# A change to a kernel

A Trainium2 kernel in Tile for eight cores. Each change is traced through the code before it is run; then its result is given, and at the end why.

## The inputs

From the reference program:

~~~python
kernel_name = 'mk_decoder_preln_d1_seqx_r4_ddf99a'
~~~

The reference program's inputs, by name, type and shape, before any split over the cores:

~~~text
x: bfloat16 [16, 256, 256]
ctx_1024: bfloat16 [16, 256, 256]
L0_attn_w_qkv: bfloat16 [256, 768]
L0_attn_w_out: bfloat16 [256, 256]
L0_xattn_igate_kernel: bfloat16 [768, 4]
L0_xattn_igate_bias: bfloat16 [4]
L0_xattn_fgate_kernel: bfloat16 [768, 4]
L0_xattn_fgate_bias: bfloat16 [4]
L0_xattn_outnorm_scale: bfloat16 [256]
L0_ffn_centroids: bfloat16 [16, 256]
L0_ffn_expert_biases: bfloat16 [16]
L0_ffn_Wr: bfloat16 [16, 256, 256]
L0_ffn_br: bfloat16 [16, 256]
L0_ffn_Ws: bfloat16 [2, 256, 256]
L0_ffn_bs: bfloat16 [2, 256]
~~~

## The kernel

This version passes the check below. Parts that the changes do not touch are left out, as marked.

~~~python
import ml_dtypes
import numpy as np
import concourse.bass as bass
import concourse.tile as tile
from concourse import mybir
F32 = mybir.dt.float32
BF16 = mybir.dt.bfloat16
ALU = mybir.AluOpType
ACT = mybir.ActivationFunctionType
AX = mybir.AxisListType
P = 128
BIG = 1.0e30
# ... lines 13 to 20 left out
def _tables():
# ... lines 22 to 24 left out
    st = np.repeat(np.sin(freqs), 2, axis=1)
    st[:, 0::2] *= -1.0
    cs = np.tile(np.concatenate([ct.T, st.T], axis=0), (4, 1))
    i = np.arange(128)
    ntri = np.where(i[:, None] <= i[None, :], -1.0, 0.0)
# ... lines 30 to 33 left out
    mtr = np.where(i[None, :] >= i[:, None], 0.0, -BIG)
    hcol = np.zeros((128, 4), np.float32)
    for h in range(4):
        for j in range(2):
            hcol[32 * j + h, h] = 1.0
    cenb = ident - (i[:, None] // 64 == i[None, :] // 64) / 64.0
    ca = np.concatenate([ident, perm], axis=1).astype(ml_dtypes.bfloat16)
    cb = np.concatenate([mnat, mnat, mtr, mtr, cenb, ntri, -np.ones((128, 128)), hcol], axis=1).astype(ml_dtypes.bfloat16)
    return cs.astype(np.float32), nid, ca, cb
def kernel(tc, ins, outs):
    nc = tc.nc
    x, ctx = ins["x"], ins["ctx_1024"]
    wqkv, wout = ins["L0_attn_w_qkv"], ins["L0_attn_w_out"]
    wig, big_, wfg, bfg = (ins["L0_xattn_igate_kernel"], ins["L0_xattn_igate_bias"], ins["L0_xattn_fgate_kernel"], ins["L0_xattn_fgate_bias"])
    osc = ins["L0_xattn_outnorm_scale"]
    cen, eb = ins["L0_ffn_centroids"], ins["L0_ffn_expert_biases"]
    Wr, br, Ws, bs = ins["L0_ffn_Wr"], ins["L0_ffn_br"], ins["L0_ffn_Ws"], ins["L0_ffn_bs"]
    out = outs[0]
    V, S, G, T = nc.vector, nc.scalar, nc.gpsimd, nc.tensor
    cs_np, nid_np, ca_np, cb_np = _tables()
    d_cs = nc.inline_tensor(cs_np, name="c_cs")
# ... lines 55 to 74 stand in the diff
        wq_sb = C.tile([P, 2, 768], BF16, name="wq_sb")
        nc.scalar.dma_start(out=wq_sb[:], in_=wqkv.rearrange("(c p) n -> p c n", p=P))
        ca = C.tile([P, 256], BF16, name="ca")
        nc.sync.dma_start(out=ca[:], in_=d_ca[:])
        S.preload_act_table_set("natural_log_exp_and_others")
        cst = C.tile([P, 256], F32, name="cst")
        nc.sync.dma_start(out=cst[:], in_=d_cs[:])
        nc.sync.dma_start(out=x_sb[:, 2:4, :], in_=xv[:, 2:4, :])
        wr_sb = C.tile([P, 2, 2, 256], BF16, name="wr_sb")
        nc.sync.dma_start(out=wr_sb[:], in_=Wr.rearrange("e (c p) d -> p e c d", p=P))
        ctx_sb = C.tile([P, 4, 256], BF16, name="ctx_sb")
        nc.sync.dma_start(out=ctx_sb[:], in_=ctx.rearrange("b (t p) d -> p (b t) d", p=P))
        cb = C.tile([P, 900], BF16, name="cb")
        nc.sync.dma_start(out=cb[:], in_=d_cb[:])
        wo_sb = C.tile([P, 2, 256], BF16, name="wo_sb")
        nc.sync.dma_start(out=wo_sb[:], in_=wout.rearrange("(c p) n -> p c n", p=P))
        nid4 = C.tile([4, 4], F32, name="nid4")
        nc.sync.dma_start(out=nid4[:], in_=d_nid[:])
        wg_sb = C.tile([P, 6, 2, 4], BF16, name="wg_sb")
        nc.sync.dma_start(out=wg_sb[:, :, 0, :], in_=wfg.rearrange("(c p) n -> p c n", p=P))
        nc.sync.dma_start(out=wg_sb[:, :, 1, :], in_=wig.rearrange("(c p) n -> p c n", p=P))
        gbrow = C.tile([1, 8], BF16, name="gbrow")
        nc.sync.dma_start(out=gbrow[:, 0:4], in_=bfg.rearrange("(o h) -> o h", o=1))
        nc.sync.dma_start(out=gbrow[:, 4:8], in_=big_.rearrange("(o h) -> o h", o=1))
# ... lines 99 to 114 left out
        ntri2, ntri, nones = cb[:, 640:896], cb[:, 640:768], cb[:, 768:896]
# ... lines 116 to 119 left out
        ones_row = C.tile([1, 256], BF16, name="ones_row")
        G.memset(ones_row[:], 1.0)
        half_row = C.tile([2, 128], BF16, name="half_row")
        G.memset(half_row[:], 0.5)
        onesf = C.tile([4, 256], F32, name="onesf")
        G.memset(onesf[:], 1.0)
# ... lines 126 to 128 left out
        ones_col = C.tile([P, 1], BF16, name="ones_col")
        V.memset(ones_col[:], 1.0)
        mrs = []
        for b in range(2):
            mr = C.tile([P, 256], BF16, name=f"mr{b}")
            G.memset(mr[:].bitcast(F32), 0.0)
            mrs.append(mr)
        gb2 = C.tile([1, 2, 8], BF16, name="gb2")
        junk = C.tile([P, 512], BF16, name="junk")
        V.memset(junk[:].bitcast(F32), 0.0)
        def warm(n, cols=512):
            pw = mm_tile([P, 512])
# ... lines 141 to 148 left out
        for t in range(4):
            m = C.tile([P, 8], F32, name=f"m2f{t}")
            G.memset(m[:], 3.0e38)
            m2f.append(m)
        def rstd_of(src_tiles, n, tag):
            mv = W.tile([P, n, 2], F32, name=f"mv{tag}", tag=f"mv{tag}")
            sts = []
            for s in src_tiles:
                st = W.tile([P, 6], F32, name="bnst", tag="bnst", bufs=4)
                V.bn_stats(out=st[:], in_=s)
                sts.append(st)
            for i, st in enumerate(sts):
                V.bn_aggr(out=mv[:, i, :], in_=st[:])
            ln = W.tile([P, n], F32, name=f"ln{tag}", tag=f"ln{tag}")
            S.activation(out=ln[:], in_=mv[:, :, 1], func=ACT.Ln, bias=eps[:])
            rs = W.tile([P, n], F32, name=f"rs{tag}", tag=f"rs{tag}")
            S.activation(out=rs[:], in_=ln[:], func=ACT.Exp, scale=-0.5)
# ... lines 166 to 168 left out
        def wprep(e):
            pt = tr_tile([P, 2, 256])
            for dc in range(2):
                for oc in range(2):
                    T.transpose(pt[:, dc, oc * 128 : oc * 128 + 128], wr_sb[:, e, oc, dc * 128 : dc * 128 + 128], ident)
            V.tensor_copy(out=wrt_my[:, e, :, :], in_=pt[:])
            if e == 0:
                return
            with tc.collective(replica_groups=[list(range(8))], shared_outs=[wrt[:]], sems=1) as cc:
                (recv,) = cc.sems
                inc = cc.remote_dma_broadcast_einops(
                    wrt[:], wrt_my[:].rearrange("p e c o -> p (e c o)"), remote_sem=recv, repeat="R p f -> S p R f"
                )
                cc.wait_inc(recv, inc, acquire=[wrt[:]])
        wpad = C.tile([P, 2, 32, 32], BF16, name="wpad")
        wqh = wq_sb[:, :, 0:512].rearrange("p c (h d) -> p c h d", d=16)
        def pad_weights(hs, copy):
            copy(out=wpad[:, :, hs, 0:16], in_=wqh[:, :, hs, :])
            for r in range(2):
                copy(out=wpad[:, :, hs, 16 + r : 32 : 2], in_=wqh[:, :, hs, 1 - r : 16 : 2])
# ... lines 189 to 194 left out
        ctxT = C.tile([P, 2, 512], BF16, name="ctxT")
        wsT = C.tile([P, 2, 256], BF16, name="wsT")
        cenT = C.tile([P, 2, 16], BF16, name="cenT")
        wg8 = C.tile([P, 4, 8], BF16, name="wg8")
        def front_stats(b):
            return rstd_of([x_sb[:, t, :] for t in (2 * b, 2 * b + 1)], 2, "a")
        def normed(src, b, mv_rs):
            mv, rs = mv_rs
            xns = []
            for i in range(2):
                xn = W.tile([P, 256], BF16, name="xn", tag="xn", bufs=4)
                V.tensor_scalar(out=xn[:], in0=src[:, 2 * b + i, :], scalar1=mv[:, i, 0:1], scalar2=rs[:, i : i + 1], op0=ALU.subtract, op1=ALU.mult)
                xns.append(xn)
            return xns
        def front_tr(b, xns, copy):
# ... lines 210 to 213 left out
            copy(out=xnT[:, :, b * 256 : b * 256 + 256], in_=pt[:])
        qcss = [C.tile([P, 4, 256], BF16, name=f"qcs{b}") for b in range(2)]
        def front_qk(b, g2, side):
            csb = cst[:].unsqueeze(1).to_broadcast([P, 2, 256])
            gs = slice(2 * g2, 2 * g2 + 2)
            hb, dst = ((0, qcss[b][:, gs, :]), (16, kT[:, b, gs, :]))[side]
            pp = mm_tile([P, 2, 256])
# ... lines 221 to 230 left out
            V.tensor_tensor(out=dst, in0=pp[:], in1=csb, op=ALU.mult)
        def front_perm(b, g2, copy):
            pr = mm_tile([P, 2, 256])
            for k in range(2):
                T.matmul(pr[:, k, :], lhsT=perm, rhs=qcss[b][:, 2 * g2 + k, :], start=True, stop=True)
            copy(out=qT1[:, b, 2 * g2 : 2 * g2 + 2, :], in_=pr[:])
        def front_v(b):
            pv = mm_tile([P, 2, 256])
# ... lines 239 to 242 left out
            for i in range(2):
                S.copy(out=vaug[:, b, :, i, :, 0:16], in_=pv[:, i, :].rearrange("p (g h d) -> p g h d", g=4, h=4))
        def scores(PA, b, s_):
            g, jp = divmod(s_, 2)
            ps = PA.tile([P, 2, 512], F32, name="sc", tag="sc", bufs=2)
            for jj in range(WARM_S):
                T.matmul(ps[:, jj, 384:512], lhsT=junk[:, 0:128], rhs=junk[:, 0:128], start=True, stop=True)
            for jj in range(2):
                j = 2 * jp + jj
                r = slice(32 * j, 32 * j + 32)
                T.matmul(ps[:, jj, 0:256], lhsT=kT[r, b, g, 0:128], rhs=qT1[r, b, g, :], start=True, stop=True)
                T.matmul(ps[:, jj, 256:384], lhsT=kT[r, b, g, 128:256], rhs=qT1[r, b, g, 128:256], start=True, stop=True)
            return ps
        def probs(ps):
            pT = W.tile([P, 2, 512], BF16, name="pT", tag="pT", bufs=4)
            S.activation(out=pT[:, :, 0:384], in_=ps[:, :, 0:384], func=ACT.Exp, scale=0.25)
# ... lines 259 to 262 left out
        on = C.tile([P, 2, 2, 2, 2, 64], BF16, name="on")
        oaccs = {}
        def pv_step(b, s_, pT):
            if s_ % 4 == 0:
                oaccs[b] = mm_tile([P, 2, 2, 4, 17])
            oacc = oaccs[b]
            g, jp = divmod(s_, 2)
            g2 = g % 2
            for jj in range(2):
                h = 2 * jp + jj
                T.matmul(oacc[:, 0, g2, h, :], lhsT=pT[:, jj, 0:128], rhs=vaug[:, b, g, 0, h, :], start=True, stop=True)
                T.matmul(oacc[:, 1, g2, h, :], lhsT=pT[:, jj, 128:256], rhs=vaug[:, b, g, 0, h, :], start=True, stop=False)
                T.matmul(oacc[:, 1, g2, h, :], lhsT=pT[:, jj, 256:384], rhs=vaug[:, b, g, 1, h, :], start=False, stop=True)
            if s_ % 4 == 3:
                ov = oacc[:].rearrange("p i g h d -> p (i g h) d")
                ri = ria[:, b, s_ // 4, :]
                V.reciprocal(out=ri, in_=ov[:, :, 16])
                V.tensor_tensor(
                    out=on[:, b, s_ // 4].rearrange("p i g (h d) -> p (i g h) d", d=16),
                    in0=ov[:, :, 0:16],
                    in1=ri.unsqueeze(2).to_broadcast([P, 16, 16]),
                    op=ALU.mult,
                )
        oTs = {}
        def out_tr(b, i, copy):
# ... lines 288 to 290 left out
            oTs[b, i] = W.tile([P, 2, 128], BF16, name="oT", tag="oT", bufs=4)
            copy(out=oTs[b, i][:], in_=pt[:])
        def out_proj(b, i):
            t = 2 * b + i
            pa = mm_tile([P, 256])
# ... lines 296 to 298 left out
        def redo(b):
# ... lines 300 to 302 left out
            onr = W.tile([P, 2, 2, 2, 64], BF16, name="onr", tag="onr", bufs=1)
            of = onr[:].rearrange("p c g i f -> p (c g i f)")
            with tc.For_i(0, 4, 1) as ig:
                qc = W.tile([P, 256], BF16, name="qc", tag="qc", bufs=1)
                V.tensor_copy(out=qc[:], in_=qf[:, bass.ds(ig * 256 + b * 1024, 256)])
                kc = W.tile([P, 256], BF16, name="kc", tag="kc", bufs=1)
                V.tensor_copy(out=kc[:], in_=kf[:, bass.ds(ig * 256 + b * 1024, 256)])
                va = W.tile([P, 2, 4, 17], BF16, name="va", tag="va", bufs=1)
                V.tensor_copy(out=va[:].rearrange("p i h d -> p (i h d)"), in_=vf[:, bass.ds(ig * 136 + b * 544, 136)])
                bk = mm_tile([P, 512])
                oacc = bk[:, 256:392].rearrange("p (i h d) -> p i h d", i=2, h=4)
                for h in range(4):
                    r = slice(32 * h, 32 * h + 32)
                    sn = W.tile([P, 512], F32, name="sn", tag="sn", bufs=1)
# ... lines 317 to 322 left out
                    nm = W.tile([P, 2], F32, name="nmr", tag="nmr", bufs=1)
                    V.tensor_reduce(out=nm[:, 0:1], in_=sn[:, 0:128], axis=AX.X, op=ALU.max, negate=True)
                    V.tensor_reduce(out=nm[:, 1:2], in_=sn[:, 128:384], axis=AX.X, op=ALU.max, negate=True)
                    V.tensor_scalar(out=nm[:], in0=nm[:], scalar1=0.25, scalar2=None, op0=ALU.mult)
                    pb = W.tile([P, 384], BF16, name="pb", tag="pb", bufs=1)
                    S.activation(out=pb[:, 0:128], in_=sn[:, 0:128], func=ACT.Exp, scale=0.25, bias=nm[:, 0:1])
                    S.activation(out=pb[:, 128:384], in_=sn[:, 128:384], func=ACT.Exp, scale=0.25, bias=nm[:, 1:2])
                    pt = tr_tile([P, 384])
                    for k in range(3):
                        T.transpose(pt[:, 128 * k : 128 * k + 128], pb[:, 128 * k : 128 * k + 128], ident)
                    pT = W.tile([P, 384], BF16, name="pTr", tag="pTr", bufs=1)
                    V.tensor_copy(out=pT[:], in_=pt[:])
                    v0, v1 = va[:, 0, h, :], va[:, 1, h, :]
                    T.matmul(oacc[:, 0, h, :], lhsT=pT[:, 0:128], rhs=v0, start=True, stop=True)
                    T.matmul(oacc[:, 1, h, :], lhsT=pT[:, 128:256], rhs=v0, start=True, stop=False)
                    T.matmul(oacc[:, 1, h, :], lhsT=pT[:, 256:384], rhs=v1, start=False, stop=True)
                ov = oacc.rearrange("p i h d -> p (i h) d")
                ri = W.tile([P, 8], F32, name="rir", tag="rir", bufs=1)
                V.reciprocal(out=ri[:], in_=ov[:, :, 16])
                V.tensor_tensor(
                    out=of[:, bass.ds(ig * 128, 128)].rearrange("p (h d) -> p h d", d=16),
                    in0=ov[:, :, 0:16],
                    in1=ri[:].unsqueeze(2).to_broadcast([P, 8, 16]),
                    op=ALU.mult,
                )
            for c in range(2):
                V.tensor_copy(out=on[:, b, c], in_=onr[:, c].rearrange("p g i f -> p i g f"))
            for i in range(2):
                out_tr(b, i, V.tensor_copy)
                out_proj(b, i)
            mlstm_tr(b, normed(x1, b, mlstm_stats(b)))
# ... lines 354 to 361 stand in the diff
            mx = W.tile([P, 2], BF16, name="mx", tag="mx")
            rr = ria[:, b].rearrange("p c h -> p (c h)")
            V.tensor_reduce(out=mx[:, 0:1], in_=rr, axis=AX.X, op=ALU.max)
            V.tensor_reduce(out=mx[:, 1:2], in_=rr, axis=AX.X, op=ALU.min)
            pm = tr_tile([1, 2, 128])
            for k in range(2):
                T.transpose(pm[:, k, :], mx[:, k : k + 1], ident)
            m2 = W.tile([1, 2], F32, name="m2", tag="m2")
            V.tensor_reduce(out=m2[:, 0:1], in_=pm[:, 0, :], axis=AX.X, op=ALU.max)
            V.tensor_reduce(out=m2[:, 1:2], in_=pm[:, 1, :], axis=AX.X, op=ALU.min)
            lo = W.tile([1, 1], F32, name="lo", tag="lo")
            V.tensor_scalar(out=lo[:], in0=m2[:, 1:2], scalar1=1e-25, scalar2=None, op0=ALU.is_lt)
            fl = W.tile([1, 1], mybir.dt.int32, name="fl", tag="fl")
            V.scalar_tensor_tensor(out=fl[:], in0=m2[:, 0:1], scalar=1e15, in1=lo[:], op0=ALU.is_gt, op1=ALU.max)
            return fl
        def prep_ctxT(b):
            pt = tr_tile([P, 2, 256])
            for i in range(2):
                for c in range(2):
                    T.transpose(pt[:, c, i * 128 : i * 128 + 128], ctx_sb[:, 2 * b + i, c * 128 : c * 128 + 128], ident)
            V.tensor_copy(out=ctxT[:, :, b * 256 : b * 256 + 256], in_=pt[:])
        def prep_vc(b, copy):
            pv = mm_tile([P, 2, 256])
            for i in range(2):
                for c in range(2):
                    tk = slice((2 * b + i) * 128, (2 * b + i) * 128 + 128)
                    T.matmul(pv[:, i, c * 128 : c * 128 + 128], lhsT=ctxT[:, c, tk], rhs=cenb, start=True, stop=True)
            copy(out=vc[:, 2 * b : 2 * b + 2, :, :], in_=pv[:].rearrange("p i (h d) -> p i h d", d=64))
        def prep_gw():
            wgv = wg_sb[:].rearrange("p c g h -> p c (g h)")
            G.tensor_scalar(out=wg8[:, 0:2], in0=wgv[:, 0:2], scalar1=8.0, scalar2=None, op0=ALU.mult)
            G.tensor_tensor(out=wg8[:, 2:4], in0=wgv[:, 2:4], in1=wgv[:, 4:6], op=ALU.add)
            G.tensor_copy(out=gb2[:], in_=gbrow[:].unsqueeze(1).to_broadcast([1, 2, 8]))
            G.tensor_tensor(out=wsm[:], in0=ws_sb[:, 0], in1=ws_sb[:, 1], op=ALU.add)
        wsm = C.tile([P, 2, 256], BF16, name="wsm")
        def prep_b():
            po = mm_tile([P, 256])
            T.matmul(po[:], lhsT=ones_row[:, 0:128], rhs=osc_row[:], start=True, stop=True)
            V.tensor_copy(out=oscb[:], in_=po[:])
            pt = tr_tile([P, 2, 256])
            for dc in range(2):
                for oc in range(2):
                    T.transpose(pt[:, dc, oc * 128 : oc * 128 + 128], wsm[:, oc, dc * 128 : dc * 128 + 128], ident)
            V.tensor_scalar(out=wsT[:], in0=pt[:], scalar1=0.5, scalar2=None, op0=ALU.mult)
            pt = tr_tile([P, 2, 16])
            for c in range(2):
                T.transpose(pt[:, c, :], cen_sb[:, c * 128 : c * 128 + 128], ident[0:16, 0:16])
            V.tensor_copy(out=cenT[:], in_=pt[:])
        qTs = [C.tile([P, 2, 256], BF16, name=f"mq{b}") for b in range(2)]
        def mlstm_stats(b):
            return rstd_of([x1[:, t, :] for t in (2 * b, 2 * b + 1)], 2, "b")
        def mlstm_tr(b, xns, dve=False):
            pt = tr_tile([P, 2, 256])
            for i in range(2):
                for c in range(2):
                    T.transpose(pt[:, c, i * 128 : i * 128 + 128], xns[i][:, c * 128 : c * 128 + 128], ident)
            if dve:
                V.tensor_scalar(out=qTs[b][:], in0=pt[:], scalar1=0.125, scalar2=None, op0=ALU.mult)
# ... lines 420 to 437 stand in the diff
            for i in range(2):
# ... lines 439 to 445 stand in the diff
            S.activation(out=ex[:], in_=fp, func=ACT.Abs)
            S.activation(out=ex[:], in_=ex[:], func=ACT.Exp, scale=-1.0)
            S.activation(out=ex[:], in_=ex[:], func=ACT.Ln, bias=one_c[:])
            V.scalar_tensor_tensor(out=lf[:], in0=fp, scalar=0.0, in1=ex[:], op0=ALU.min, op1=ALU.subtract)
            lfh = W.tile([P, 2, 4], BF16, name="lfh", tag="lfh")
            lfl = W.tile([P, 2, 4], BF16, name="lfl", tag="lfl")
            V.tensor_copy(out=lfh[:], in_=lf[:])
            V.tensor_tensor(out=lfl[:], in0=lf[:], in1=lfh[:], op=ALU.subtract)
            ai = W.tile([P, 2, 4], F32, name="ai", tag="ai")
            V.tensor_copy(out=ai[:], in_=pf[:, :, 4:8])
# ... lines 456 to 480 stand in the diff
            for i in range(2):
                gt["cs_mm", b](pcs[:, 1, i, :], i, False)
                T.matmul(pcs[:, 1, i, :], lhsT=M[:, i * 128 : i * 128 + 128], rhs=nid4[:], start=False, stop=True, skip_group_check=True)
            et = W.tile([P, 2, 4], F32, name="et", tag="et")
            S.activation(out=et[:], in_=pcs[:, 1], func=ACT.Exp)
# ... lines 486 to 504 stand in the diff
            S.activation(out=D[:, 0:256], in_=pd[:, 0:256], func=ACT.Exp, bias=at[:, 0, h : h + 1])
            S.activation(out=D[:, 256:384], in_=pd[:, 256:384], func=ACT.Exp, bias=at[:, 1, h : h + 1])
            dg = D[:].rearrange("p (a m) -> p a m", a=2)[:, :, 0:128]
            G.affine_select(out=dg, in_=dg, pattern=[[0, 2], [1, 128]], compare_op=ALU.is_ge, fill=0.0, base=0, channel_multiplier=-1)
            cm = W.tile([P, 384], BF16, name="cm", tag="cm", bufs=4)
            V.tensor_tensor(out=cm[:], in0=qks[:, hb, :], in1=D[:, 0:384], op=ALU.mult)
            return cm
# ... lines 512 to 526 stand in the diff
            et = gt["et", b]
            dn = gt["pcs", b][:, 2]
            sq = W.tile([P, 2, 4, 64], F32, name="sq", tag="sq")
            ss = W.tile([P, 2, 4], F32, name="ss", tag="ss")
            for i in range(2):
                S.activation(out=sq[:, i], in_=cv[:, i], func=ACT.Square)
            den = W.tile([P, 2, 4], F32, name="den", tag="den")
            V.scalar_tensor_tensor(out=den[:], in0=dn, scalar=-1.0, in1=et[:], op0=ALU.mult, op1=ALU.max)
            V.tensor_tensor(out=den[:], in0=den[:], in1=dn, op=ALU.max)
            V.tensor_scalar(out=den[:], in0=den[:], scalar1=1e-6, scalar2=None, op0=ALU.add)
            r = W.tile([P, 2, 4], F32, name="r", tag="r")
            V.reciprocal(out=r[:], in_=den[:])
            for i in range(2):
                V.tensor_reduce(out=ss[:, i], in_=sq[:, i], axis=AX.X, op=ALU.add)
            V.tensor_tensor(out=ss[:], in0=ss[:], in1=r[:], op=ALU.mult)
            V.tensor_tensor(out=ss[:], in0=ss[:], in1=r[:], op=ALU.mult)
            S.activation(out=ss[:], in_=ss[:], func=ACT.Ln, scale=1.0 / 64, bias=eps[:])
            S.activation(out=ss[:], in_=ss[:], func=ACT.Exp, scale=-0.5)
            V.tensor_tensor(out=r[:], in0=r[:], in1=ss[:], op=ALU.mult)
            nm = W.tile([P, 2, 4, 64], BF16, name="nm", tag="nm")
            for i, t in enumerate(Ts):
                V.tensor_tensor(out=nm[:, i], in0=cv[:, i], in1=r[:, i].unsqueeze(2).to_broadcast([P, 4, 64]), op=ALU.mult)
                nv = nm[:, i].rearrange("p h d -> p (h d)")
                V.tensor_tensor(out=nv, in0=nv, in1=oscb[:], op=ALU.mult)
# ... lines 551 to 553 left out
        ms = {}
        def moe_u(t):
            mv, rs = rstd_of([x2[:, t, :]], 1, "c")
            ub = W.tile([P, 256], BF16, name="ub", tag="ub")
            V.tensor_scalar(out=ub[:], in0=x2[:, t, :], scalar1=mv[:, 0, 0:1], scalar2=rs[:], op0=ALU.subtract, op1=ALU.mult)
            s1 = W.tile([P, 2], F32, name="s1", tag="s1")
            G.tensor_scalar(out=s1[:, 0:1], in0=rs[:], scalar1=1.0, scalar2=None, op0=ALU.add)
            G.tensor_tensor(out=s1[:, 1:2], in0=rs[:], in1=mv[:, 0, 0:1], op=ALU.mult)
            xu = W.tile([P, 256], F32, name="xu", tag="xu")
            G.tensor_scalar(out=xu[:], in0=x2[:, t, :], scalar1=s1[:, 0:1], scalar2=s1[:, 1:2], op0=ALU.mult, op1=ALU.subtract)
# ... lines 564 to 567 left out
            S.copy(out=uT[:], in_=pt[:])
            ms[t] = [uT, xu]
        def moe_route(t):
            uT, _ = ms[t]
            g4 = g4s[t]
            pr = mm_tile([P, 16])
            for c in range(2):
                T.matmul(pr[:], lhsT=uT[:, c, :], rhs=cenT[:, c, :], start=c == 0, stop=False)
            T.matmul(pr[:], lhsT=ones_row[:, 0:128], rhs=eb_sb[:], start=False, stop=True)
            sc = W.tile([P, 16], F32, name="scr", tag="scr")
            V.tensor_copy(out=sc[:], in_=pr[:])
            m8 = W.tile([P, 8], F32, name="m8", tag="m8")
            V.max(out=m8[:], in_=sc[:])
            nmx = W.tile([P, 1], F32, name="nmx", tag="nmx")
            V.tensor_scalar(out=nmx[:], in0=m8[:, 0:1], scalar1=-1.0, scalar2=None, op0=ALU.mult)
            e = W.tile([P, 16], F32, name="e", tag="e")
            es = W.tile([P, 1], F32, name="es", tag="es")
            S.activation(out=e[:], in_=sc[:], func=ACT.Exp, bias=nmx[:], accum_out=es[:])
            V.tensor_copy(out=m2f[t][:, 0:2], in_=m8[:, 0:2])
            rep = W.tile([P, 16], F32, name="rep", tag="rep")
            V.match_replace(out=rep[:], in_to_replace=m2f[t][:], in_values=sc[:], imm_value=-3.0e38)
            V.reciprocal(out=es[:], in_=es[:])
            V.scalar_tensor_tensor(out=e[:], in0=rep[:], scalar=-3.0e38, in1=e[:], op0=ALU.is_equal, op1=ALU.mult)
            V.tensor_scalar(out=g4[:, :, 0:16], in0=e[:].unsqueeze(1).to_broadcast([P, 4, 16]), scalar1=es[:], scalar2=None, op0=ALU.mult)
        def moe_gT(t):
            pg = tr_tile([P, 128])
            T.transpose(pg[:], g4s[t][:].rearrange("p a b -> p (a b)"), ident)
            gT = W.tile([P, 128], BF16, name="gT", tag="gT")
            V.tensor_copy(out=gT[:], in_=pg[:])
# ... lines 597 to 610 stand in the diff
                T.matmul(pb[:, e4, :], lhsT=ident[r, e_ : e_ + 1].to_broadcast([32, 128]), rhs=gT[r, :], start=True, stop=True)
            gbc = W.tile([P, 4, 128], BF16, name="gbc", tag="gbc", bufs=4)
            S.copy(out=gbc[:], in_=pb[:])
            gu = W.tile([P, 4, 2, 128], BF16, name="gu", tag="gu", bufs=8)
            V.tensor_tensor(
                out=gu[:],
                in0=uT[:].unsqueeze(1).to_broadcast([P, 4, 2, 128]),
                in1=gbc[:].unsqueeze(2).to_broadcast([P, 4, 2, 128]),
                op=ALU.mult,
            )
            ms[t][4][k] = gu
        def moe_mm(t, k):
            po, gu = ms[t][3], ms[t][4][k]
            for e4 in range(4):
                e_ = 4 * k + e4
                for c in range(2):
                    off = (e_ % 2) * 512 + c * 256
                    T.matmul(po[:], lhsT=gu[:, e4, c, :], rhs=wrt[:, e_ // 2, off : off + 256], start=False, stop=e_ == 15 and c == 1)
        def moe_out(t):
            xu, po = ms[t][1], ms[t][3]
            V.tensor_tensor(out=osb[:, t, :], in0=po[:], in1=xu[:], op=ALU.add)
        def gather(t):
            with tc.collective(replica_groups=[list(range(8))], shared_outs=[oall[:, t]], sems=1) as cc:
                (recv,) = cc.sems
                inc = cc.remote_dma_broadcast_einops(oall[:, t], osb[:, t, :], remote_sem=recv, repeat="R p f -> S p R f")
# ... lines 636 to 640 left out
        VC = V.tensor_copy
        with tc.manual_schedule(engines={PE, DVE}):
            warm(10)
            st0 = front_stats(0)
            pad_weights(slice(0, 16), VC)
            xn0 = normed(x_sb, 0, st0)
            front_tr(0, xn0, S.copy)
            pad_weights(slice(16, 32), VC)
            warm(3)
            st1 = front_stats(1)
            front_qk(0, 0, 0)
            front_qk(0, 0, 1)
            front_qk(0, 1, 0)
            xn1 = normed(x_sb, 1, st1)
            front_perm(0, 0, S.copy)
            front_qk(0, 1, 1)
            front_v(0)
            front_tr(1, xn1, VC)
            front_perm(0, 1, S.copy)
        prep_gw()
        steps = [(b, s_) for b in range(2) for s_ in range(8)]
        st = {}
        with tc.manual_schedule(engines={PE}):
            with tc.psum_pool(name="psa", bufs=2) as PA:
                extra = {
                    0: [lambda: front_qk(1, 0, 0)],
                    1: [lambda: front_qk(1, 0, 1)],
                    2: [lambda: front_v(1)],
                    3: [lambda: front_qk(1, 1, 0)],
                    4: [lambda: front_qk(1, 1, 1)],
# ... lines 671 to 683 stand in the diff
                for k, sb in enumerate(steps):
                    pTs.append(probs(pend[k]))
                    if k + 2 < 16:
# ... lines 687 to 761 stand in the diff
                    if t + 1 < 4:
                        moe_base(t + 1)
                        if t + 2 < 4:
                            moe_u(t + 2)
                        moe_mm(t + 1, 0)
                        if t + 2 < 4:
                            moe_route(t + 2)
                        moe_mm(t + 1, 1)
                        if t + 2 < 4:
                            moe_gT(t + 2)
~~~

## The check

Each version is built for the chip and then run in the instruction-level simulator with its race detector on. The run must end, and the outputs must be finite and agree with the reference within bounds. A version can fail by a data race, a semaphore race, a deadlock, NaN or inf, wrong values, a read of memory that it has not written, or a refusal by the build. The simulator fills memory that was never written with NaN and refuses most reads of bytes that still belong to an earlier tile. Tile gives a tile its slot at its first write; tiles of one tag take their slots in the order in which the code first writes them, while other ready work may be reordered; a deadlock over slots is found when the kernel is built.

## Change 1, to the kernel above

~~~diff
--- before.py
+++ after.py
@@ -55,20 +55,26 @@
     d_nid = nc.inline_tensor(nid_np, name="c_nid")
     d_ca = nc.inline_tensor(ca_np, name="c_ca")
     d_cb = nc.inline_tensor(cb_np, name="c_cb")
-    with tc.sbuf_pool(name="cst", bufs=1) as C, tc.sbuf_pool(name="wk", bufs=2) as W, tc.psum_pool(name="ps", bufs=4) as PS:
+    with tc.sbuf_pool(name="cst", bufs=1) as C, tc.sbuf_pool(name="wk", bufs=2) as W, tc.psum_pool(name="ps", bufs=3) as PS:
         fixed = {}
         def view(ap, shape):
             n = int(np.prod(shape[1:]))
             ap = ap[:, 0:n]
             return ap if len(shape) == 2 else ap.rearrange("p (a f) -> p a f", a=shape[1])
+        rg = {"n": 0, "pool": None}
+        def ring(shape, dt, name):
+            rg["n"] += 1
+            if rg["pool"] is not None and rg["n"] % 4 == 0:
+                return rg["pool"].tile(shape, dt, name=name, tag="h", bufs=1)
+            return PS.tile(shape, dt, name=name, tag="g", bufs=3)
         def tr_tile(shape, dt=BF16):
             if "tr" in fixed:
                 return view(fixed["tr"], shape)
-            return PS.tile(shape, dt, name="tr", tag="g", bufs=4)
+            return ring(shape, dt, "tr")
         def mm_tile(shape):
             if "mm" in fixed:
                 return view(fixed["mm"], shape)
-            return PS.tile(shape, F32, name="mm", tag="g", bufs=4)
+            return ring(shape, F32, "mm")
         x_sb = C.tile([P, 4, 256], BF16, name="x_sb")
         xv = x.rearrange("b (t p) d -> p (b t) d", p=P)
         nc.sync.dma_start(out=x_sb[:, 0:2, :], in_=xv[:, 0:2, :])
@@ -354,8 +360,8 @@
         def redo_if_unsafe(b, fl):
             flag = nc.values_load(fl[0:1, 0:1], skip_runtime_bounds_check_because="the flag is a comparison result, 0 or 1")
             with tc.If(flag != 0, preferred_fallthrough_block=False):
-                fixed["mm"] = PS.tile([P, 512], F32, name="mm", tag="g", bufs=4)
-                fixed["tr"] = PS.tile([P, 512], BF16, name="tr", tag="g", bufs=4)
+                fixed["mm"] = PS.tile([P, 512], F32, name="mm", tag="g", bufs=3)
+                fixed["tr"] = PS.tile([P, 512], BF16, name="tr", tag="g", bufs=3)
                 redo(b)
                 fixed.clear()
         def unsafe_flag(b):
@@ -420,18 +426,20 @@
             else:
                 S.mul(out=qTs[b][:], in_=pt[:], mul=0.125)
         gt = {}
-        def gates_ctx(PB, b):
+        def gates_ctx(pool, b):
             o = b * 256
-            pf = PB.tile([P, 2, 8], F32, name="pf", tag="h", bufs=4)
-            prow = PB.tile([4, 256], F32, name="prow", tag="h", bufs=4)
-            T.matmul(pf[:].rearrange("p i k -> p (i k)"), lhsT=ones_row[:, 0:128], rhs=gb2[:].rearrange("p i k -> p (i k)"), start=True, stop=False, skip_group_check=True)
+            gp = pool.tile([P, 512], F32, name="gp", tag=f"gp{b}", bufs=1)
+            prow = gp[0:4, 0:256]
+            pf = gp[:, 256:272].rearrange("p (i k) -> p i k", i=2)
+            pcs = gp[:, 272:296].rearrange("p (a i h) -> p a i h", a=3, i=2)
+            T.matmul(gp[:, 256:272], lhsT=ones_row[:, 0:128], rhs=gb2[:].rearrange("p i k -> p (i k)"), start=True, stop=False, skip_group_check=True)
             for i in range(2):
                 for c in range(2):
                     T.matmul(pf[:, i, :], lhsT=ctxT[:, c, o + i * 128 : o + i * 128 + 128], rhs=wg8[:, 2 + c, :], start=False, stop=False, skip_group_check=True)
-            T.matmul(prow[:], lhsT=gbrow[:, 4:8], rhs=ones_row[:], start=True, stop=False, skip_group_check=True)
-            for c in range(2):
-                T.matmul(prow[:], lhsT=wg8[:, 2 + c, 4:8], rhs=ctxT[:, c, o : o + 256], start=False, stop=False, skip_group_check=True)
-            gt["pf", b], gt["prow", b] = pf, prow
+            T.matmul(prow, lhsT=gbrow[:, 4:8], rhs=ones_row[:], start=False, stop=False, skip_group_check=True)
+            for c in range(2):
+                T.matmul(prow, lhsT=wg8[:, 2 + c, 4:8], rhs=ctxT[:, c, o : o + 256], start=False, stop=False, skip_group_check=True)
+            gt["pf", b], gt["prow", b], gt["pcs", b] = pf, prow, pcs
         def gates_q(b):
             pf, prow = gt["pf", b], gt["prow", b]
             qT = qTs[b]
@@ -439,7 +447,7 @@
                 for c in range(2):
                     T.matmul(pf[:, i, :], lhsT=qT[:, c, i * 128 : i * 128 + 128], rhs=wg8[:, c, :], start=False, stop=c == 1, skip_group_check=True)
             for c in range(2):
-                T.matmul(prow[:], lhsT=wg8[:, c, 4:8], rhs=qT[:, c, :], start=False, stop=False, skip_group_check=True)
+                T.matmul(prow, lhsT=wg8[:, c, 4:8], rhs=qT[:, c, :], start=False, stop=False, skip_group_check=True)
             lf = W.tile([P, 2, 4], F32, name="lf", tag="lf")
             ex = W.tile([P, 2, 4], F32, name="ex", tag="ex")
             fp = pf[:, :, 0:4]
@@ -456,25 +464,24 @@
             gt["lf", b], gt["ai", b] = (lfh, lfl), ai
         def gates_cs(b):
             prow, lfs = gt["prow", b], gt["lf", b]
-            mr = mrs[b]
-            for tl in lfs:
-                T.matmul(prow[:], lhsT=tl[:, 0, :], rhs=ntri2, start=False, stop=False, skip_group_check=True)
-                T.matmul(prow[:, 128:256], lhsT=tl[:, 1, :], rhs=ntri, start=False, stop=tl is lfs[1], skip_group_check=True)
-            M = W.tile([4, 256], F32, name="M", tag="M")
-            V.tensor_tensor_scan(out=M[:], data0=onesf[:], data1=prow[:], initial=-3.0e38, op0=ALU.mult, op1=ALU.max)
-            V.tensor_scalar(out=mr[0:4], in0=M[:], scalar1=-1.0, scalar2=None, op0=ALU.mult)
-            V.scalar_tensor_tensor(out=mr[32:36], in0=M[:], scalar=-1.0, in1=mr[0:4], op0=ALU.mult, op1=ALU.subtract)
-            pcs = mm_tile([P, 3, 2, 4])
+            mr, pcs = mrs[b], gt["pcs", b]
             def cs_mm(dst, i, last):
                 todo = [(ntri, 0)] if i == 0 else [(nones, 0), (ntri, 1)]
                 todo = [(w, tl[:, ii, :]) for tl in lfs for w, ii in todo]
                 for k, (w, rhs) in enumerate(todo):
-                    T.matmul(dst, lhsT=w, rhs=rhs, start=k == 0, stop=last and k == len(todo) - 1, skip_group_check=True)
+                    T.matmul(dst, lhsT=w, rhs=rhs, start=False, stop=last and k == len(todo) - 1, skip_group_check=True)
+            for tl in lfs:
+                T.matmul(prow, lhsT=tl[:, 0, :], rhs=ntri2, start=False, stop=False, skip_group_check=True)
+                T.matmul(prow[:, 128:256], lhsT=tl[:, 1, :], rhs=ntri, start=False, stop=tl is lfs[1], skip_group_check=True)
             for i in range(2):
                 cs_mm(pcs[:, 0, i, :], i, True)
+            M = W.tile([4, 256], F32, name="M", tag="M")
+            V.tensor_tensor_scan(out=M[:], data0=onesf[:], data1=prow, initial=-3.0e38, op0=ALU.mult, op1=ALU.max)
+            V.tensor_scalar(out=mr[0:4], in0=M[:], scalar1=-1.0, scalar2=None, op0=ALU.mult)
+            V.scalar_tensor_tensor(out=mr[32:36], in0=M[:], scalar=-1.0, in1=mr[0:4], op0=ALU.mult, op1=ALU.subtract)
             at = W.tile([P, 2, 4], F32, name="at", tag="at")
             V.tensor_tensor(out=at[:], in0=gt["ai", b][:], in1=pcs[:, 0], op=ALU.add)
-            gt["pcs", b], gt["at", b], gt["M", b] = pcs, at, M
+            gt["at", b], gt["M", b] = at, M
             gt["cs_mm", b] = cs_mm
         def gates_e(b):
             pcs, M = gt["pcs", b], gt["M", b]
@@ -486,19 +493,19 @@
             gt["et", b] = et
         cvs = {}
         qks = C.tile([P, 8, 384], BF16, name="qks")
-        def qk_raw(PB, b, h, copy):
+        def qk_raw(b, h, copy):
             o = b * 256
             qT = qTs[b]
             r = slice(64 * (h % 2), 64 * (h % 2) + 64)
             hp = h // 2
-            pk = PB.tile([P, 384], F32, name="pk", tag="h", bufs=4)
+            pk = mm_tile([P, 384])
             T.matmul(pk[:, 0:256], lhsT=ctxT[r, hp, o : o + 128], rhs=qT[r, hp, :], start=True, stop=True)
             T.matmul(pk[:, 256:384], lhsT=ctxT[r, hp, o + 128 : o + 256], rhs=qT[r, hp, 128:256], start=True, stop=True)
             copy(out=qks[:, 4 * b + h, :], in_=pk[:])
-        def decay(PB, b, h):
+        def decay(b, h):
             hb = 4 * b + h
             at, mr = gt["at", b], mrs[b]
-            pd = PB.tile([P, 384], F32, name="pd", tag="h", bufs=4)
+            pd = mm_tile([P, 384])
             T.matmul(pd[:, 0:256], lhsT=hcol[:, h : h + 1].to_broadcast([P, 128]), rhs=mr[:], start=True, stop=True)
             T.matmul(pd[:, 256:384], lhsT=hcol[:, h : h + 1].to_broadcast([P, 128]), rhs=mr[:, 128:256], start=True, stop=True)
             D = W.tile([P, 512], BF16, name="D", tag="D", bufs=4)
@@ -512,15 +519,15 @@
         def values(b, h, cm):
             t0, t1_ = 2 * b, 2 * b + 1
             if h == 0:
-                cvs[b] = mm_tile([P, 2, 4, 64])
+                cvs[b] = rg["pool"].tile([P, 2, 4, 64], F32, name="cv", tag="cv", bufs=2)
             cv = cvs[b]
             dn = gt["pcs", b][:, 2]
             T.matmul(cv[:, 0, h, :], lhsT=cm[:, 0:128], rhs=vc[:, t0, h, :], start=True, stop=True)
-            T.matmul(dn[:, 0, h : h + 1], lhsT=cm[:, 0:128], rhs=ones_col[:], start=True, stop=True)
+            T.matmul(dn[:, 0, h : h + 1], lhsT=cm[:, 0:128], rhs=ones_col[:], start=False, stop=True, skip_group_check=True)
             T.matmul(cv[:, 1, h, :], lhsT=cm[:, 128:256], rhs=vc[:, t0, h, :], start=True, stop=False)
             T.matmul(cv[:, 1, h, :], lhsT=cm[:, 256:384], rhs=vc[:, t1_, h, :], start=False, stop=True)
-            T.matmul(dn[:, 1, h : h + 1], lhsT=cm[:, 128:256], rhs=ones_col[:], start=True, stop=False)
-            T.matmul(dn[:, 1, h : h + 1], lhsT=cm[:, 256:384], rhs=ones_col[:], start=False, stop=True)
+            T.matmul(dn[:, 1, h : h + 1], lhsT=cm[:, 128:256], rhs=ones_col[:], start=False, stop=False, skip_group_check=True)
+            T.matmul(dn[:, 1, h : h + 1], lhsT=cm[:, 256:384], rhs=ones_col[:], start=False, stop=True, skip_group_check=True)
         def mlstm_out(b):
             Ts = (2 * b, 2 * b + 1)
             cv = cvs[b]
@@ -597,14 +604,15 @@
             ms[t] += [gT, None, {}]
         def moe_base(t):
             uT, gT = ms[t][0], ms[t][2]
-            po = ms[t][3] = mm_tile([P, 256])
+            po = ms[t][3] = rg["pool"].tile([P, 256], F32, name="po", tag="cv", bufs=2)
             T.matmul(po[:], lhsT=half_row[:], rhs=bss[:], start=True, stop=False)
             for c in range(2):
                 T.matmul(po[:], lhsT=uT[:, c, :], rhs=wsT[:, c, :], start=False, stop=False)
             T.matmul(po[:], lhsT=gT[0:16, :], rhs=brs[:], start=False, stop=False)
-        def moe_gu(PB, t, k):
+        def moe_gu(t, k):
             uT, gT = ms[t][0], ms[t][2]
-            pb = PB.tile([P, 4, 128], F32, name="pb", tag="h", bufs=4)
+            pool, tag = ((PS, "gp0"), (rg["pool"], "gp1"))[t > 0 and k % 2]
+            pb = pool.tile([P, 4, 128], F32, name="pb", tag=tag, bufs=1)
             r = slice(32 * k, 32 * k + 32)
             for e4 in range(4):
                 e_ = 32 * k + 4 * k + e4
@@ -671,13 +679,13 @@
                     5: [lambda: front_perm(1, 0, VC)],
                     6: [lambda: front_perm(1, 1, VC)],
                     7: [lambda: prep_ctxT(0)],
-                    8: [lambda: prep_ctxT(1)],
+                    8: [],
                     9: [lambda: out_tr(0, 0, VC), lambda: out_tr(0, 1, VC)],
                     10: [lambda: out_proj(0, 0), lambda: out_proj(0, 1), lambda: st.update(x0=normed(x1, 0, mlstm_stats(0)))],
-                    11: [lambda: wprep(0)],
-                    12: [lambda: st.update(f0=unsafe_flag(0))],
-                    13: [lambda: wprep(1)],
-                    14: [lambda: mlstm_tr(0, st["x0"], True), lambda: redo_if_unsafe(0, st["f0"])],
+                    11: [lambda: st.update(f0=unsafe_flag(0))],
+                    12: [lambda: prep_ctxT(1)],
+                    13: [lambda: gates_ctx(PS, 0)],
+                    15: [lambda: mlstm_tr(0, st["x0"], True), lambda: redo_if_unsafe(0, st["f0"]), lambda: gates_q(0)],
                 }
                 pend = [scores(PA, *steps[0]), scores(PA, *steps[1])]
                 pTs = []
@@ -687,75 +695,79 @@
                         pend.append(scores(PA, *steps[k + 2]))
                     if k > 0:
                         pv_step(*steps[k - 1], pTs[k - 1])
+                    if k == 15:
+                        pv_step(*steps[15], pTs[15])
                     for f in extra.get(k, ()):
                         f()
-                pv_step(*steps[15], pTs[15])
-            with tc.psum_pool(name="psb", bufs=4) as PB:
-                gates_ctx(PB, 0)
-                gates_q(0)
+            with tc.psum_pool(name="psb", bufs=1) as PB:
+                rg["pool"] = PB
+                cms = {}
+                qk_raw(0, 0, S.copy)
                 out_tr(1, 0, S.copy)
                 out_tr(1, 1, S.copy)
-                qk_raw(PB, 0, 0, S.copy)
+                qk_raw(0, 1, S.copy)
                 out_proj(1, 0)
                 out_proj(1, 1)
                 x1q = normed(x1, 1, mlstm_stats(1))
                 gates_cs(0)
-                qk_raw(PB, 0, 1, S.copy)
                 fl1 = unsafe_flag(1)
+                qk_raw(0, 2, S.copy)
+                qk_raw(0, 3, S.copy)
                 prep_vc(0, S.copy)
+                gates_ctx(PB, 1)
+                wprep(0)
                 gates_e(0)
-                cms = {}
-                cms[0, 0] = decay(PB, 0, 0)
-                cms[0, 1] = decay(PB, 0, 1)
-                qk_raw(PB, 0, 2, VC)
-                qk_raw(PB, 0, 3, VC)
+                cms[0, 0] = decay(0, 0)
+                cms[0, 1] = decay(0, 1)
                 mlstm_tr(1, x1q)
                 redo_if_unsafe(1, fl1)
-                gates_ctx(PB, 1)
-                cms[0, 2] = decay(PB, 0, 2)
+                gates_q(1)
+                cms[0, 2] = decay(0, 2)
+                cms[0, 3] = decay(0, 3)
+                qk_raw(1, 0, VC)
                 values(0, 0, cms[0, 0])
-                gates_q(1)
-                cms[0, 3] = decay(PB, 0, 3)
                 values(0, 1, cms[0, 1])
-                qk_raw(PB, 1, 0, VC)
+                gates_cs(1)
                 values(0, 2, cms[0, 2])
-                qk_raw(PB, 1, 1, VC)
-                prep_b()
                 values(0, 3, cms[0, 3])
                 mlstm_out(0)
-                gates_cs(1)
-                qk_raw(PB, 1, 2, VC)
-                qk_raw(PB, 1, 3, VC)
+                qk_raw(1, 1, S.copy)
+                prep_b()
+                qk_raw(1, 2, S.copy)
+                qk_raw(1, 3, S.copy)
                 prep_vc(1, S.copy)
+                wprep(1)
                 gates_e(1)
-                cms[1, 0] = decay(PB, 1, 0)
-                cms[1, 1] = decay(PB, 1, 1)
+                cms[1, 0] = decay(1, 0)
+                cms[1, 1] = decay(1, 1)
+                cms[1, 2] = decay(1, 2)
+                cms[1, 3] = decay(1, 3)
                 moe_u(0)
+                values(1, 0, cms[1, 0])
+                values(1, 1, cms[1, 1])
+                moe_route(0)
                 moe_u(1)
-                cms[1, 2] = decay(PB, 1, 2)
-                values(1, 0, cms[1, 0])
-                moe_route(0)
-                cms[1, 3] = decay(PB, 1, 3)
-                values(1, 1, cms[1, 1])
-                moe_route(1)
                 values(1, 2, cms[1, 2])
                 values(1, 3, cms[1, 3])
                 mlstm_out(1)
                 moe_gT(0)
-                for k in range(4):
-                    moe_gu(PB, 0, k)
+                moe_gu(0, 0)
+                moe_gu(0, 1)
+                moe_route(1)
                 moe_base(0)
                 moe_mm(0, 0)
+                moe_gu(0, 2)
+                moe_gu(0, 3)
                 moe_gT(1)
                 moe_mm(0, 1)
                 for t in range(4):
                     if t + 1 < 4:
-                        moe_gu(PB, t + 1, 0)
-                        moe_gu(PB, t + 1, 1)
+                        moe_gu(t + 1, 0)
+                        moe_gu(t + 1, 1)
                     moe_mm(t, 2)
                     if t + 1 < 4:
-                        moe_gu(PB, t + 1, 2)
-                        moe_gu(PB, t + 1, 3)
+                        moe_gu(t + 1, 2)
+                        moe_gu(t + 1, 3)
                     moe_mm(t, 3)
                     moe_out(t)
                     gather(t)
~~~

### Trace

**Step 1. The hunks.**
- Pools: `PS` goes to `bufs=3`. A new `ring` counts calls, and once `rg["pool"]` is set it sends every fourth tile to tag `h` with one slot.
- `redo_if_unsafe`: its two fixed tiles use tag `g` with 3 slots.
- `gates_ctx`: `pf`, `prow` and `pcs` become views of one bank `gp`, tags `gp0` and `gp1`.
- `gates_q`, `gates_cs`: operands follow; the pcs matmuls now use `start=False`, and the M scan moves after them.
- `qk_raw`, `decay`: tiles come from the ring.
- `values`: `cv` gets tag `cv` with 2 slots; the `dn` matmuls use `start=False`.
- `moe_base`: `po` shares tag `cv`. `moe_gu`: `pb` uses `gp0` or `gp1`.
- `extra`: `wprep` leaves; `gates_ctx(PS, 0)` and `gates_q(0)` come in at steps 13 and 15; `mlstm_tr` moves from 14 to 15.
- Main sequence: `pv_step(15)` moves to k=15, and the PB phase is reordered, `prep_b()` and `wprep` included.

**Step 2. Do the PSUM banks fit?** `g` takes 3 and `gp0` takes 1, so PS holds 4. `sc` is `[P, 2, 512]` F32, 4 KiB or 2 banks, times 2 is 4. The PA phase totals 8. PB holds `h` 1, `cv` 2 and `gp1` 1, which is 4, again 8 with PS. The Trainium skill's PSUM page gives 8 banks of 2 KiB. `cv` is 2*4*64 = 512 floats, exactly one bank. The space is exactly used and legal.

**Step 3. Does one bank hold three accumulations correctly?** The only `start=True` is `T.matmul(gp[:, 256:272], lhsT=ones_row[:, 0:128], ...)`, with M=128, so it clears the bits of the whole bank on all four quadrants. The PSUM page states that later groups without the flag overwrite where bits are clear, provided their columns are disjoint.
- `prow` uses columns 0..255, `pf` 256..271, `pcs` 272..295.
- `prow` has M=4 and sets bits on partitions 0-31 of columns 0..255 only, which no other view uses.
- `pcs[:, 0, 0, :]`: the first cs_mm matmul overwrites, the next adds. `pcs[:, 1, i]` does likewise and then adds the `nid4` product.
- `dn[:, 0, h]` gets one overwrite; `dn[:, 1, h]` gets an overwrite and then an add, each h on its own column.

PE is under `manual_schedule(engines={PE})`, so the clearing matmul comes first. Accumulation is right.

**Step 4. Are engines kept off one bank at once?** The DVE scan of `prow`, the ACT read of `pcs[:, 1]` and the PE writes of `dn` now share a bank of one tile. Tile orders same-bank pairs of engines within a tensor. M is read from `prow` after its last write `prow[:, 128:256]`, in code order. No unordered pair appears.

**Step 5. Can slots deadlock?**
- At k=15 `pTs.append(probs(pend[15]))` precedes `pv_step(*steps[15], pTs[15])`, so the operand exists.
- During the score steps `oacc` holds one `g` slot, leaving two for short tiles. Its last step is s_=7 at k=15, before the If takes two `g` slots, so those slots can come free.
- `gp0` holds b=0 from k=13 until `mlstm_out(0)` reads `dn`. Its next user is `moe_gu(0, 0)`, later in code.
- `gp1` holds b=1 until `mlstm_out(1)`. Its next user is `moe_gu(1, 1)`; at t=0 the index `t > 0 and k % 2` is False and picks `gp0` for all four.
- `cv`: cvs[0], cvs[1], then po 0..3. Each po ends at `moe_out(t)`, before `moe_base(t+1)`.
- `cm` has 4 slots: the four of b=0 are consumed by `values(0, *)` before `decay(1, 0)`, and the four of b=1 fit.

No cycle follows from the printed lines.

**Step 6. Do the moved `extra` entries find their data?** `gates_ctx(PS, 0)` at 13 reads `ctxT` columns 0..255, written by `prep_ctxT(0)` at 7, and `wg8`, `gb2` from `prep_gw`, traced earlier. `unsafe_flag(0)` at 11 reads `ria[:, 0]`, complete after `pv_step(steps[7])` at k=8. `gates_q(0)` at 15 follows `mlstm_tr(0, ...)` and the redo, which write `qTs[0]`. `gates_ctx(PB, 1)` needs `prep_ctxT(1)`, at 12. All are written first.

**Step 7. Is `wrt` ready for the experts?** `wprep(0)` fills `wrt_my[:, 0]`. `wprep(1)` fills the rest and broadcasts with `cc.wait_inc(recv, inc, acquire=[wrt[:]])`. Both stand before `moe_mm(0, 0)`, which first reads `wrt`. The move closes there.

**Step 8. Is every product of `prep_b` written before its readers?** It writes three things: `V.tensor_copy(out=oscb[:], in_=po[:])`, `wsT` and `cenT`.
- `cenT` is read in `moe_route(0)` and `wsT` in `moe_base(0)`, both far after the new place.
- `oscb` is read in `mlstm_out`: `V.tensor_tensor(out=nv, in0=nv, in1=oscb[:], op=ALU.mult)`.

The old order was `prep_b()`, `values(0, 3, ...)`, `mlstm_out(0)`. The new order is `values(0, 3, cms[0, 3])`, `mlstm_out(0)`, `qk_raw(1, 1, S.copy)`, `prep_b()`. So the call for b=0, with t=0 and t=1, is traced while no printed line has written `oscb`.

**Step 9. Could Tile's scheduling rescue that read?** Dependencies are tracked by access history as instructions are traced. The DVE multiply is recorded first and the copy into `oscb` second, so the pair becomes a write that waits for an earlier read. Nothing makes the multiply wait for the later copy. Under that edge the read comes first on every schedule. `oscb` belongs to `C` and gets its slot at its first write, so at the multiply it has neither slot nor content.

**Step 10. Could an earlier writer exist?** The declaration of `oscb` is in lines left out, and no printed line but the one in `prep_b` writes it. That copy writes the whole tile from the ones-times-`osc_row` product, which is the visible means of filling it. An earlier fill is not assumed.

**Step 11. Remaining places.** `mlstm_out(1)` follows `prep_b` and reads a filled `oscb`. `moe_route(1)` after `moe_gu(0, 1)` still precedes `moe_gT(1)`. `gu` with 8 slots never needs more than the tiles pending between `moe_gu` and `moe_mm`. These hold.

**Step 12. Weighing.** The bank sharing and the slot plan trace clean. The one fault is certain from the printed order: `mlstm_out(0)` multiplies by `oscb` before `prep_b()` writes it. The first failure should be a refused read of unwritten memory. If the read were let through, NaN fill would carry into `x2` and the outputs, a weaker second candidate. A stall over the slotless tile is third.

Verdict before the run: it reads memory that it has not written, or goes out of bounds (chance of passing: 4 in 100).

### Result

The version read memory that it had not written, or went out of bounds.

~~~text
concourse.bass_interp.WorkerFailure: Worker process crashed during simulation: 1 (exit code 1), 2 (exit code 1), 3 (exit code 1), 4 (exit code 1), 5 (exit code 1), 6 (exit code 1), 7 (exit code 1), 8 (exit code 1)
Worker 1 raised RuntimeError: Attempt to read data for sbuf tensor oscb_187 (id: 51) accessed memory that's uninitialized
(The other workers' errors are in this exception's `raised`, and on stderr.)
~~~

## Trying a fix

Step 8 found this fault. The uninitialized SBUF tensor oscb_187 of the message is the tile `oscb`, read by `mlstm_out(0)` ahead of `prep_b()`. Tracing `mlstm_out(0)` just after `prep_b()` supplies the write and leaves the new order of the printed PE work and ring calls alone.

~~~diff
--- before.py
+++ after.py
@@ -731,7 +731,7 @@
                 values(0, 2, cms[0, 2])
                 values(0, 3, cms[0, 3])
-                mlstm_out(0)
                 qk_raw(1, 1, S.copy)
                 prep_b()
+                mlstm_out(0)
                 qk_raw(1, 2, S.copy)
                 qk_raw(1, 3, S.copy)
~~~

The multiply by `oscb` now follows its copy in the trace, so Tile makes it wait. The printed body of `mlstm_out` takes no PSUM tile and issues no matmul, so ring slots likely stay as they were; `cvs[0]` and `gp0` are still released before `moe_base(0)` and `moe_gu(0, 0)`. What remains is a second fault in the shared bank `gp` that the crash hid, or a fault in the slot plan of the patched order. Chance of passing: 88 in 100.

The patched version passed the check.

The pass confirms that tracing `mlstm_out(0)` after `prep_b()` cures the fault; the patched version was not run on a chip. It gives up the early place of `mlstm_out(0)`, ahead of `qk_raw(1, 1, S.copy)`, and keeps the new place of `prep_b()`. Moving `prep_b()` ahead of `mlstm_out(0)` is another place to mend. The forecast's "likely" on ring slots allowed for the lines of `mlstm_out` left out; the pass shows no slot fault in this order.

## Why change 1 failed

The rule that decides the case is that a read is tied only to writes traced before it; a write traced later waits for the read instead. It comes from how Tile tracks accesses. Before the change, `prep_b()` stood ahead of `values(0, 3, cms[0, 3])` and `mlstm_out(0)`, which protected the multiply. The fault would remain on a chip, though this was not run: the code would scale the first batch's two tiles by whatever bytes lay in that SBUF.

The trace in hindsight. The forecast was right. Step 8 decided it by setting `prep_b()` against `mlstm_out(0)` in the new order; step 9 rightly closed off rescue by the scheduler. Step 10 rested on left-out lines, since the declaration of `oscb` is not printed; the message settles that no earlier write filled it. Step 5 asserted slot behaviour partly through unprinted code such as the rest of `out_tr`; the patched version keeps the same pools and tags, so its passing run settles the slot doubts for its own order. It keeps the shared `gp` bank of steps 3 and 4 as well. Step 12's second and third candidates were alternative symptoms of the same fault, and the message excludes both. Of step 9's remark that at the multiply `oscb` has neither slot nor content, the message shows the missing content: it reports the tensor's memory as uninitialized; the missing slot rests on the rule that a tile gets its slot at its first write.

To carry over. When a reordering moves a helper that fills several constants, list each tile it writes and find the first reader of each in the new call order; here two of three tiles were still written before their first readers and the third, `oscb`, was not.
